# A change to a kernel

A Trainium2 kernel in raw Bass. Each change is traced through the code before it is run; then its result is given, and at the end why.

## The inputs

From the reference program:

~~~python
kernel_name = 'mk_seq_postln_d4_jaxref_r8_6464d3'
~~~

The reference program's inputs, by name, type and shape:

~~~text
L0_attn_x: float32 [1, 1024, 256]
L0_attn_w_project: float32 [768, 256]
L0_attn_w_out: float32 [256, 256]
L0_ffn_w_gate: int8 [256, 1024]
L0_ffn_w_up: int8 [256, 1024]
L0_ffn_w_down: int8 [1024, 256]
L0_ffn_s_gate: float32 [1024]
L0_ffn_s_up: float32 [1024]
L0_ffn_s_down: float32 [256]
L1_attn_Wq: float32 [256, 256]
L1_attn_Wk: float32 [256, 64]
L1_attn_Wv: float32 [256, 64]
L1_attn_Wo: float32 [256, 256]
L1_attn_lam: float32 [16]
L1_ffn_gate_weight: float32 [8, 256]
L1_ffn_gate_w: float32 [8, 176, 256]
L1_ffn_up_w: float32 [8, 176, 256]
L1_ffn_down_w: float32 [8, 256, 176]
L1_ffn_sh_gate_w: float32 [352, 256]
L1_ffn_sh_up_w: float32 [352, 256]
L1_ffn_sh_down_w: float32 [256, 352]
L2_attn_w_qkv: float32 [256, 768]
L2_attn_w_out: float32 [256, 256]
L2_ffn_weight: float32 [256, 256]
L2_ffn_bias: float32 [256]
L3_attn_Wq: float32 [256, 256]
L3_attn_Wk: float32 [256, 256]
L3_attn_Wv: float32 [256, 256]
L3_attn_Wo: float32 [256, 256]
L3_ffn_W_up: float32 [1024, 256]
L3_ffn_W_gate: float32 [1024, 256]
L3_ffn_W_down: float32 [256, 1024]
~~~

## The kernel

This version passes the check below. Parts that the changes do not touch are left out, as marked.

~~~python
from contextlib import ExitStack
import numpy as np
import concourse.bass as bass
from concourse import mybir
F32 = mybir.dt.float32
BF16 = mybir.dt.bfloat16
F32R = mybir.dt.float32r
I32 = mybir.dt.int32
I8 = mybir.dt.int8
ALU = mybir.AluOpType
ACT = mybir.ActivationFunctionType
AX = mybir.AxisListType
TOP_BITS = 12
TOP = -(1 << (24 - TOP_BITS))
P = 128
S = 1024
D = 256
NT = S // P
ND = D // P
HALF = 512
TH = HALF // P
NH, HD = 16, 16
HG = 4
NG = NH // HG
STRIP = 32
ROWS = 64
DUP = ROWS // HD
TWO = P // ROWS
Q_HIGH, K_HIGH = (1, 0, 1, 0), (1, 1, 0, 0)
RING = 3
Q_PARTS = (0, 0, 1, 0, 2, 1, 1, 2)
K_PARTS = (0, 1, 0, 2, 0, 1, 2, 1)
SUB = HD // 2
NEG = -1.0e30
LOWEST = -3.0e38
EPS = 1e-5
ONES_PAIR = float(np.array([0x3F803F80], np.uint32).view(np.float32)[0])
KV = 4
WIN = 64
EW = 5
UW = 8
EXPERTS, F_EXP, F_SH = 8, 176, 352
F_MOE = EXPERTS * F_EXP + F_SH
NF_MOE = -(-F_MOE // P)
F = 1024
NF = F // P
NEXP1 = EXPERTS + 1
C_ID, C_TRI, C_MASK = 0, 128, 256
C_WMASK = 768
C_LOW8, C_LOW4, C_CNT, C_FLOOR, C_LAM = 1536, 1600, 1616, 1624, 1632
C_SG, C_SU, C_GW = 1648, 1656, 1664
C_ALL = 1680
# ... lines 53 to 68 left out
def row_selectors():
    r = np.arange(P)[:, None]
    j, copy, d = (x[None, :] for x in np.unravel_index(np.arange(P), (TWO, DUP, HD)))
    own = r % STRIP == j * HD + d
    parts = [own & (np.array(high)[copy] == k) for high in (Q_HIGH, K_HIGH) for k in (1, 0)]
    parts += [np.broadcast_to(r % ROWS // 2 == i, (P, P)) for i in range(TWO)]
    return np.stack(parts, 1).astype(np.float32)
def windowed_selectors():
    r = np.arange(P)[:, None]
    u, group, d = (x[None, :] for x in np.unravel_index(np.arange(P), (2, len(Q_PARTS), SUB)))
    one = [(r % STRIP == x * HD + u * SUB + d) & (np.array(parts)[group] == k)
           for parts in (Q_PARTS, K_PARTS) for k in range(3) for x in range(TWO)]
    bits = np.where(np.stack(one, 1), 0x3F80, 0).astype(np.uint16)
    return np.ascontiguousarray(bits.reshape(P, -1)).view(np.int32)
def expert_selector():
    f = np.arange(NF_MOE * P)
    owner = np.where(f < EXPERTS * F_EXP, f // F_EXP, EXPERTS)
    one = (owner[None, :] == np.arange(NEXP1)[:, None]) & (f < F_MOE)[None, :]
    return np.tile(one, (3, 1)).astype(np.float32)
def rope_tables():
    inv = (1.0 / 10000.0 ** (np.arange(0, HD, 2, dtype=np.float32) / np.float32(HD))).astype(np.float32)
    f = np.arange(S, dtype=np.float32)[None, :] * np.concatenate([inv, inv])[:, None]
    sign = np.where(np.arange(HD) < HD // 2, -1.0, 1.0)[:, None].astype(np.float32)
    t = np.stack([np.cos(f), np.sin(f) * sign], 1).astype(np.float32)
    return np.ascontiguousarray(np.tile(t, (P // HD, 1, 1)))
ATT, WATT, GLU, MOE, BIN, TERN = range(6)
SUBLAYERS = (ATT, GLU, WATT, MOE, ATT, BIN, ATT, TERN)
LAST_ATT = 6
LEAD = 2
E_EXP = NG * 12 * 2
W_E = ND + 12 + 2 * ND
E_USES = {ATT: 8 + 4 * NG + TH + E_EXP + 2 * NG + 8, WATT: W_E, GLU: 2 * NF + 4, MOE: 2 * NF_MOE + 4, BIN: 4, TERN: 2 * NF + 4}
def e_before(s):
    return sum(E_USES[k] for k in SUBLAYERS[:s]) - (ND if s else 0)
def e_chunk(s, i):
    return e_before(s) + i + 1 + (ND if s and i >= LEAD else 0)
OUT_FIRST = {ATT: 1, GLU: 1, WATT: 1, MOE: 1, BIN: 1, TERN: 1}
def halves_out(s):
    first = OUT_FIRST[SUBLAYERS[s]]
    return first, 1 - first
def halves_in(s):
    return halves_out(s - 1) if s else (0, 1)
STAGES = [(0, 0), (0, 1), (1, 1), (2, 1), (3, 1), (3, 0), (2, 0), (1, 0)]
MIXED = [s for s in STAGES if s[1] != STAGES[-1][1]][-1]
STEPS = [(g, qh, kb) for g, qh in STAGES for kb in range(TH * (qh + 1))]
STEP = {step: n for n, step in enumerate(STEPS)}
def span(qh, kb):
    q0 = max(qh * HALF, kb * P)
    return q0, (qh + 1) * HALF - q0
def operands(first, second):
    def build(kind, side, g, half):
        return kind, side, g, half
    early = [build("b", side, 0, first) for side in "qk"] + [build("s", side, 0, first) for side in "qk"] \
        + [build("s", "q", 1, first), ("x1",)] + [build("b", side, 0, second) for side in "qk"] \
        + [build("s", side, 0, second) for side in "qk"] + [build("s", "k", 1, first)]
    late = [("v", k) for k in range(TH)] + [build("s", side, 1, second) for side in "qk"]
    for pair in ((0, 1), (1, 1)):
        late += [build("b", side, 1, pair[0]) for side in "qk"]
        late += [build("s", side, g, pair[0]) for g in (2, 3) for side in "qk"]
    return early + late
LEAN = 600
class Clock:
    SEEN, FREED, SWITCH, TURN = 230, 90, 95, 4 * 112 + 100
    def __init__(self):
        self.pe = self.act = self.pool = 0
        self.dve = 6500
        self.e, self.r = [0, 0], [0, 0, 0]
    def tensor(self, start, cost):
        self.pe = max(self.pe, start) + cost
    def scalar(self, cost):
        self.act = max(self.act, self.pe + self.SEEN) + cost
        self.e = [self.e[1], self.act + self.FREED]
        return self.act + self.FREED
    def vector(self, cost):
        self.dve = max(self.dve, self.pe + self.SEEN) + cost
        self.r = self.r[1:] + [self.dve + self.FREED]
        return self.dve + self.FREED
def attention_plan(s):
    clock, plan, done, bases = Clock(), [], {}, []
    first, second = halves_in(s)
    build = operands(first, second)
    units = [[("max", g, t, c, i) for t in range(qh * TH, (qh + 1) * TH) for c in range(1 + qh) for i in range(TWO)]
             + [("m", g, qh)] for g, qh in STAGES]
    units = [u for stage in units for u in stage]
    exps = [("exp",) + step + (i,) for step in STEPS for i in range(TWO)]
# ... lines 154 to 157 left out
    def columns(item):
        if item[0] == "max":
            return min((item[2] + 1) * P - item[3] * HALF, HALF)
        return span(item[2], item[3])[1]
    def issue(item):
        plan.append(item)
        kind = item[0]
        start = ready(item)
# ... lines 166 to 169 left out
        elif kind == "m":
            clock.dve = max(clock.dve, start) + 650
            done[item] = clock.dve + clock.FREED
            turns.append(("mT",) + item[1:])
        elif kind == "mT":
            clock.tensor(start, clock.TURN)
# ... lines 176 to 183 left out
        elif kind == "pv":
            clock.tensor(start, 2 * clock.SWITCH + 1.675 * columns(item))
            done[item] = clock.pe
            if item[3] == TH * (item[2] + 1) - 1:
                acc = ("acc",) + item[1:3]
                plan.append(acc)
                clock.act = max(clock.act, clock.pe + clock.SEEN) + 540
                done[acc] = clock.act + clock.FREED
                accs.append(("accT",) + item[1:3])
        elif kind == "accT":
            clock.tensor(start, clock.TURN)
            done[item] = clock.vector(620 if s != LAST_ATT else 1300)
            if item[1:] == MIXED:
                out.extend([("outT",)] + [("proj", k) for k in range(TH)] + [("new",)])
        elif kind in ("outT", "new", "x1"):
            for _ in range(ND):
                clock.tensor(max(start, clock.e[0]), clock.TURN)
                done[item] = clock.scalar(560)
        elif kind == "proj":
            clock.tensor(start, 900)
            clock.vector(850)
            if item[1] == TH - 1:
                plan.append(("norm",))
                clock.dve += 4200
                done["norm"] = clock.dve + clock.FREED
        elif kind == "b":
# ... lines 210 to 212 left out
            done[item] = clock.pool + clock.FREED
            bases.append(item)
        elif kind == "s":
            clock.tensor(start, 2 * 230 + clock.SWITCH)
# ... lines 217 to 223 left out
    def wanted(item):
        n = STAGES.index((item[1], item[2] // TH))
        need = [("s", side, item[1], half) for side in "qk" for half in range(item[2] // TH + 1)]
        return need + ([("mT",) + STAGES[n - 2]] if n >= 2 else [])
    def ready(item):
        kind = item[0]
# ... lines 230 to 232 left out
        if kind == "m":
            n = STAGES.index(item[1:])
            return done[("mT",) + STAGES[n - 2]] if n >= 2 else 0
        if kind == "mT":
            n = STAGES.index(item[1:])
            if n >= 2 and (any(x[1:3] == STAGES[n - 2] for x in exps) or any(x[1:3] == STAGES[n - 2] for x in accs + pvs)):
                return None
            return max(done[("m",) + item[1:]], clock.e[0])
# ... lines 241 to 245 left out
        if kind == "pv":
            need = [("exp",) + item[1:] + (i,) for i in range(TWO)] + [("v", item[3] // 2)]
            if item[3] == 0 and STEP[item[1:]]:
                need.append(("acc",) + STEPS[STEP[item[1:]] - 1][:2])
            return None if any(x not in done for x in need) else max(done[x] for x in need)
        if kind == "accT":
            if extra:
                return None
            return max(done[("acc",) + item[1:]], clock.r[0])
        if kind == "outT":
            return done[("accT",) + MIXED]
        if kind == "proj":
            return max(done[("outT",)], clock.r[0])
        if kind == "new":
            return done["norm"]
        if kind == "x1":
            return max(6500, clock.e[0])
        if kind == "b":
            if len(bases) >= RING:
                old = bases[-RING]
                if any(("s", old[1], g, old[3]) not in done for g in (2 * old[2], 2 * old[2] + 1)):
                    return None
            return max(clock.e[0], done.get(("x1",), 0) if item[3] == second else 0)
        if kind == "s":
            return max(clock.e[0], done[("b", item[1], item[2] // 2, item[3])])
        if kind == "v":
            return max(clock.e[0], done[("x1",)])
        if kind == "suffix":
            return None if ("v", TH - 1) not in done else max(clock.r[0], done[("v", TH - 1)])
    while build or units or exps or pvs or turns or accs or out:
        while units and units[0][0] == "m":
            issue(units.pop(0))
        found = []
        for rank, queue in ((-9000, turns), (-200, pvs), (-500, accs), (-400, out), (-300, extra), (None, exps),
                            (None, units), (800, build)):
            if queue:
                at = ready(queue[0])
                if at is not None:
                    if rank is None:
                        rank = (clock.act if queue is exps else clock.dve - LEAN) - max(clock.pe, at)
                    found.append([at, rank, queue])
        if build and found[-1][2] is build:
            need = [x for x in wanted(units[0]) if x[0] == "s"] if units else []
            late = [("v", pvs[0][3] // 2)] if all(("exp",) + pvs[0][1:] + (i,) in done for i in range(TWO)) else []
            if any(x not in done for x in need + late):
                found[-1][1] = -1000
        now = [f for f in found if f[0] <= clock.pe + 30]
        queue = min(now, key=lambda f: f[1])[2] if now else min(found, key=lambda f: f[:2])[2]
        issue(queue.pop(0))
    if s == 4:
        at = plan.index(("accT",) + STAGES[-3])
        plan[at:at] = [("weights", n) for n in range(6)]
    return plan
W_SOON, W_LATE = halves_in(SUBLAYERS.index(WATT))
W_OUT, W_END = halves_out(SUBLAYERS.index(WATT))
W_FIRST = TH * W_OUT
W_HALVES = [(2, W_SOON), (2, W_LATE)] + [(tile, half) for half in (W_OUT, W_END) for tile in range(2)]
T_ORDER = [TH * half + k for half in (W_OUT, W_END) for k in range(TH)]
UNITS = [(t, g) for t in T_ORDER for g in range(NG)]
def windowed_plan():
    def rows(side, groups, half):
        return [("s", side, g, x, half) for g in groups for x in range(TWO)]
    before = [("R", 0), ("x1",), ("R", 1), ("R", 2), ("R", 3)] + rows("k", (0,), W_SOON) + rows("k", (0,), W_LATE) \
        + rows("q", (0, 1), W_OUT) + [("R", 4)] + rows("q", (2, 3), W_OUT) + [("R", 5), ("v",)]
    late = rows("q", range(NG), W_END)
    plan = []
    for k in range(len(UNITS) + 3):
        if k < len(UNITS):
            plan.append(("S", k))
            if k % 2 and late:
                plan.append(late.pop(0))
        else:
            plan.append(("flush", k))
        j = k - 3
        if j >= NG and j % NG == 0:
            plan += [("pv", j // NG - 1), ("acc", j // NG - 1)]
        if j >= 0:
            plan.append(("uT", j))
        if j > NG and j % NG == 1:
            plan.append(("accT", j // NG - 1))
        step = j - NG * TH - 2
        if 0 <= step < 8:
            plan.append([("outT",), ("proj", 0), ("proj", 1), ("proj", 2), ("proj", 3), ("norm", 0), ("norm", 1),
                         ("norm", 2)][step])
    last = NT - 1
    return before, plan + [("pv", last), ("acc", last), ("accT", last)]
PLANS = {s: attention_plan(s) for s, kind in enumerate(SUBLAYERS) if kind == ATT}
W_BEFORE, W_PLAN = windowed_plan()
W_RING = [item for item in W_PLAN if item[0] in ("S", "s")]
def w_banks(item):
    return 2 * (W_RING.index(item) + 1)
def w_tile(item):
    _, side, g, x, half = item
    return W_HALVES.index((2 if side == "k" else g // 2, half))
R_ATT = sum({"max": 2, "accT": 1, "proj": 1}.get(item[0], 0) for item in PLANS[0]) + TH
E_OF = {"b": 1, "v": 1, "s": 1, "mT": 1, "exp": 1, "x1": ND, "outT": ND, "new": ND}
BASES = {s: [item for item in plan if item[0] == "b"] for s, plan in PLANS.items()}
DIAGS = [(g, qh, kb, i) for g, qh in STAGES for kb in range(qh * TH, (qh + 1) * TH) for i in range(2)]
E_BY = {s: {item: sum(E_OF.get(x[0], 0) for x in plan[:n + 1]) for n, item in enumerate(plan)}
        for s, plan in PLANS.items()}
def e_after(s, item):
    plan = PLANS[s]
    return e_before(s) + E_BY[s][item] - (0 if s else ND * (plan.index(item) >= plan.index(("x1",))))
R_GLU = 2 * NF + NT
def uses_of_r(gi):
    n = R_ATT + R_GLU
    for item in W_BEFORE + W_PLAN:
        n += {"R": 2, "v": 1, "uT": 1, "accT": 1, "outT": ND, "proj": 1}.get(item[0], 0)
        if item == ("uT", gi):
            return n
def build(nc, t_in, out):
    with ExitStack() as ctx:
        def sb(name, shape, dt=F32):
            return ctx.enter_context(nc.sbuf_tensor(name, shape, dt))
        def sem(name):
            return ctx.enter_context(nc.semaphore(name))
        with nc.sbuf_tensor("QO", [P, NH * S], BF16) as QO, \
                nc.sbuf_tensor("KO", [P, NH * S], BF16) as KO, \
                nc.sbuf_tensor("PB", [P, 2 * HG * HALF], F32) as PB, \
                nc.sbuf_tensor("parts", [P, 2, 3, S], BF16) as parts, \
                nc.sbuf_tensor("WF", [P, 2 * ND * F_MOE], F32) as WF:
# ... lines 367 to 371 left out
        X = sb("X", [P, NT, D])
        xT = sb("xT", [P, ND, S])
        V = sb("V", [P, NT * NH, STRIP])
        rest = sb("rest", [P, 2, HALF])
        A = sb("A", [P, NT, D])
        acc = sb("acc", [P, 2, HALF])
        WA = [sb(f"WA{i}", [P, ND * 4 * D]) for i in range(2)]
        WB = sb("WB", [P, ND, D])
        biasB = sb("biasB", [P, D])
        sdown = sb("sdown", [P, D])
        cst = sb("cst", [P, C_ALL])
        idb = sb("idb", [P, P], BF16)
        wmaskb = sb("wmaskb", [P, 2, P], BF16)
        ones = sb("ones", [P, P])
        sel_r = sb("sel_r", [P, 3 * TWO, P], F32R)
        ms = sb("ms", [P, 2, HALF], F32R)
        y_f = sb("y_f", [P, 2, HALF])
        junk = sb("junk", [P, 3, HALF], BF16)
        nms_r = sb("nms_r", [P, 2, TH, P], F32R)
        pmx = sb("pmx", [P, 2, 3, NT, HG])
        nm = sb("nm", [P, 2, NT, HG])
        em = sb("em", [P, 2, NT, HG])
        rc = sb("rc", [P, 2, HALF // STRIP])
        stats = sb("stats", [P, NT, 6])
        mv = sb("mv", [P, NT, 2])
        lnv = sb("lnv", [P, 4, TH])
        wm = sb("wm", [P, 6, NT, EXPERTS])
        wmx = sb("wmx", [P, NT, NEXP1])
        wp = sb("wp", [P, NT, 3, NEXP1], BF16)
        tern = sb("tern", [P, 24])
        r12 = sb("r12", [P, NT, NH, 2])
        nm2 = sb("nm2", [P, 4, HG])
        cc = sb("cc", [P, 4, 2, HG])
        q_op = QO[:, :].rearrange("p (h n) -> p h n", h=NH)
        qd, kd = (t[:, :].rearrange("p (g n) -> p g n", g=NH // TWO) for t in (QO_r, KO_r))
        base = parts_r[:, :].rearrange("p (r k n) -> p r k n", r=RING, k=2)
        tri = cst[:, C_MASK:C_MASK + HALF]
        kw_op = KO[:, 0:KV * (WIN + S)].rearrange("p (h n) -> p h n", h=KV)
        q_two = QO[:, :].rearrange("p (g i x n) -> p g x i n", g=NG, i=TWO, x=TWO)
        k_two = KO[:, 0:KV * (WIN + S)].rearrange("p (i x n) -> p x i n", i=TWO, x=TWO)
# ... lines 412 to 445 left out
        def w_att(s, lo, n):
            w = {0: 0, 2: 1, 4: 0, 6: 1}[s]
            width = 4 * D if s != 2 else 960
            v = WA[w][:, 0:ND * width].rearrange("p (c n) -> p c n", c=ND)
            return v[:, :, lo:lo + n]
        bank = [ctx.enter_context(nc.psum_tensor(f"bank{i}", [P, HALF], F32)) for i in range(3)]
        pair = [ctx.enter_context(nc.psum_tensor(f"pair{i}", [P, 2, HALF], F32)) for i in range(2)]
        pvb = ctx.enter_context(nc.psum_tensor("pvb", [P, HALF], F32))
        r_full, r_free = sem("r_full"), sem("r_free")
        e_full, e_free = sem("e_full"), sem("e_free")
        dve_step = sem("dve_step")
# ... lines 457 to 468 left out
        mp_ready = sem("mp_ready")
# ... lines 470 to 473 left out
        em_ready = sem("em_ready")
# ... lines 475 to 495 left out
        def a_of(s):
            return {0: 0, 4: 1, 6: 2}[s]
# ... lines 498 to 501 left out
        def _(sp):
            def load(dst, src, s):
                sp.dma_start(dst, src).then_inc(s, 16)
# ... lines 505 to 516 left out
            for s in range(len(SUBLAYERS)):
# ... lines 518 to 526 left out
                if s == 4:
                    sp.wait_ge(mp_ready, len(STAGES) + 2)
                    load(WF[:, 0:2 * ND * F + NF * D], t_in["tern_w"], ld_tern)
                if SUBLAYERS[s] == WATT:
# ... lines 531 to 549 left out
        def _(pool):
            steps = 0
            def step(ins):
                nonlocal steps
                steps += 1
                ins.then_inc(pool_step, 1)
                pool.wait_ge(pool_step, steps)
            def blank_v(n):
                step(pool.memset(V[:, :, :], 0.0))
                pool.memset(V[:, :, HD:HD + 1], 1.0).then_inc(v_blank, 1)
                pool.wait_ge(v_blank, n)
            def last_bits(s):
                for i in range(2 * NF):
                    n = 2 * NF * int(s > 1) + i
                    pool.wait_ge(h_first, n + 1)
                    pool.tensor_tensor(hid_k[i // NF][:, 1, i % NF, :], rest[:, i % 2, :], acc[:, i % 2, :], ALU.subtract)\
                        .then_inc(h_last, 1)
            def causal_half(s, item):
                _, g, qh, kb, i = item
                pool.wait_ge(e_free, e_after(s, item))
                p2 = pb[:, STEP[g, qh, kb] % 2, 2 * i:2 * i + 2, 0:P]
                pool.affine_select(p2, p2, pattern=[[0, 2], [1, P]], compare_op=ALU.is_ge, fill=0.0, base=0,
                                   channel_multiplier=-1).then_inc(causal, 1)
            def low_part(s, n, item):
                pool.wait_ge(e_free, e_after(s, item))
                pool.tensor_tensor(base[:, n % RING, 1, :], y_f[:, n % 2, :], base[:, n % RING, 0, :].bitcast(F32),
                                   ALU.subtract).then_inc(low_ready, 1)
            def ternary():
                for k, w, w_r in ternary_pieces:
                    step(pool.tensor_scalar(tt[:, :], w, tern[:, 6 + k:7 + k], 1.0, ALU.is_gt, ALU.mult))
                    yield
                    step(pool.tensor_scalar(w, w, tern[:, 9 + k:10 + k], 1.0, ALU.is_lt, ALU.mult))
                    yield
                    step(pool.tensor_tensor(w_r, w, tt[:, :], ALU.subtract))
                    yield
                pool.memset(tt[:, 0:1], 0.0).then_inc(tern_ready, 1)
            def attention(s, between):
                n = len(STAGES) * a_of(s)
                for item in PLANS[s]:
                    if item[0] == "b":
                        low_part(s, n, item)
                        n += 1
                        if n == len(STAGES) + 2 and s == 4:
                            pool.wait_ge(xn_ready, NT * s)
                            blank_v(3)
# ... lines 595 to 612 left out
            def lowest(i):
                tile, half = W_HALVES[i]
                rows = P if tile < 2 else KV * HD
                pool.wait_ge(w_mid, i + 1)
                pool.tensor_tensor(piece[0:rows, i % 4, 2, :], w_buf[i % 2][0:rows, 1, :], piece[0:rows, i % 4, 1, :],
                                   ALU.subtract).then_inc(w_lo, 1)
# ... lines 619 to 643 left out
        def _(act):
            e_used = 0
            def e_slot():
                nonlocal e_used
                e_used += 1
                act.wait_ge(e_full, e_used)
                return pair[(e_used - 1) % 2]
            def copy_transposed(half):
                for c in range(ND):
                    ps = e_slot()
                    act.activation(xT[:, c, half * HALF:(half + 1) * HALF], ps[:, 0, :], ACT.Copy).then_inc(e_free, 1)
            def cast_constants():
                act.wait_ge(ld_cst, 16)
                act.activation(idb[:, :], idf, ACT.Copy).then_inc(cast_ready, 1)
                act.activation(wmaskb[:, :, :], cst[:, C_WMASK:C_WMASK + 2 * P].rearrange("p (k n) -> p k n", k=2), ACT.Copy)\
                    .then_inc(cast_ready, 1)
            def attention(s):
                scale = 1.0 / 32 if s == LAST_ATT else 0.25
                a = a_of(s)
                n_acc = ACC0[s]
                n_base = len(STAGES) * a
                if s == 0:
                    act.wait_ge(ld_pick, 16)
# ... lines 667 to 670 left out
                for item in PLANS[s]:
                    if item == ("x1",):
                        if s:
                            copy_transposed(halves_in(s)[1])
                        else:
                            cast_constants()
                    if item[0] == "b":
                        ps = e_slot()[:, 0, :]
                        if n_base >= 2:
                            act.wait_ge(low_ready, n_base - 1)
                        act.activation(y_f[:, n_base % 2, :], ps, ACT.Copy)
                        act.activation(base[:, n_base % RING, 0, :], ps, ACT.Copy).then_inc(e_free, 1)
                        n_base += 1
                    if item[0] == "s":
                        _, side, g, half = item
                        to = qd if side == "q" else kd
                        act.activation(to[:, TWO * g:TWO * g + TWO, half * HALF:(half + 1) * HALF], e_slot()[:, :, :],
                                       ACT.Copy).then_inc(e_free, 1)
                    if item[0] == "mT":
                        _, g, qh = item
                        n = len(STAGES) * a + STAGES.index((g, qh))
                        if s == LAST_ATT:
                            ts = slice(qh * TH, (qh + 1) * TH)
                            act.wait_ge(mp_ready, n + 1)
                            act.activation(em[:, n % 2, ts, :], nm[:, n % 2, ts, :], ACT.Exp, scale=scale)\
                                .then_inc(em_ready, 1)
                        act.activation(ms[:, n % 2, :], e_slot()[:, 0, :], ACT.Copy).then_inc(e_free, 1)
                    if item[0] == "exp":
                        _, g, qh, kb, i = item
                        st = STEP[g, qh, kb]
                        n = span(qh, kb)[1]
                        if s == st == i == 0:
                            act.wait_ge(glu_ready, 2)
                        if st >= 2 and i == 0:
                            act.wait_ge(pv_done, PV0[s] + st - 1)
                        ps = e_slot()
                        act.activation(pb[:, st % 2, 2 * i:2 * i + 2, 0:n], ps[:, :, 0:n], ACT.Exp, scale=scale)\
                            .then_inc(e_free, 1)
                    if item[0] == "acc":
                        _, g, qh = item
                        act.wait_ge(pv_done, PV0[s] + STEP[g, qh, TH * (qh + 1) - 1] + 1)
                        act.activation(acc[:, n_acc % 2, :], pvb[:, :], ACT.Copy).then_inc(acc_ready, 1)
                        n_acc += 1
# ... lines 714 to 722 left out
            def windowed(s):
                n_acc = ACC0[s]
                def highest(i):
                    rows = P if W_HALVES[i][0] < 2 else KV * HD
                    act.wait_ge(w_rows, i + 1)
                    act.activation(piece[0:rows, i % 4, 0, :], w_buf[i % 2][0:rows, 0, :], ACT.Copy).then_inc(w_hi, 1)
                def spread_to(item):
                    _, side, g, x, half = item
                    if side == "q":
                        return q_two[:, g, x, :, half * HALF:(half + 1) * HALF]
                    return k_two[:, x, :, WIN + half * HALF:WIN + (half + 1) * HALF]
                for item in W_BEFORE:
                    if item[0] == "x1":
                        copy_transposed(halves_in(s)[1])
                    if item[0] == "R":
# ... lines 738 to 740 left out
                for item in W_PLAN:
                    if item[0] == "s":
                        n = w_banks(item)
                        act.wait_ge(w_full, n)
                        act.activation(spread_to(item), pair[(n // 2 - 1) % 2][:, :, :], ACT.Copy).then_inc(w_free, 2)
                    if item[0] == "S":
                        k = item[1]
                        t, g = UNITS[k]
                        slot = pair[(w_banks(item) // 2 - 1) % 2]
                        if k >= EW:
                            act.wait_ge(r_full, uses_of_r(k - EW))
                        for z in range(2):
                            act.wait_ge(wmax_ready, 2 * k + z + 1)
                            for hh in range(HG):
                                last = act.activation(ew[k % EW][:, z, hh, :], slot[:, z, hh * P:(hh + 1) * P], ACT.Exp,
                                                      bias=nm2[:, (2 * k + z) % 4, hh:hh + 1],
                                                      accum_out=r12[:, t, g * HG + hh, z:z + 1])
# ... lines 758 to 764 left out
            def ffn(s, nf, gate_scale, n_hid=None):
                def typed(i):
                    act.wait_ge(h_first, n_hid + i + 1)
                    act.activation(hid_k[i // nf][:, 0, i % nf, :], acc[:, i % 2, :], ACT.Copy).then_inc(h_typed, 1)
                for i in range(2 * nf):
                    fc = i % nf
                    rows = P if nf == NF or fc < nf - 1 else F_MOE - P * (nf - 1)
                    ps = e_slot()
                    act.activation(sg[0:rows, i % 4, :], ps[0:rows, 0, :], ACT.Silu, scale=gate_scale(fc))\
                        .then_inc(e_free, 1)
                    if i == LEAD - 1:
                        copy_transposed(halves_in(s)[1])
                        if SUBLAYERS[s] == MOE:
                            act.wait_ge(logit_max, 1)
                            act.activation(wm[:, 1, :, :], wm[:, 0, :, :], ACT.Exp).then_inc(logit_exp, 1)
                            act.wait_ge(ld_sel, 16)
                            act.activation(selb[:, :], selF[:, :], ACT.Copy).then_inc(cast_ready, 1)
# ... lines 782 to 787 left out
            for s in range(len(SUBLAYERS)):
                kind = SUBLAYERS[s]
                if kind == ATT:
                    attention(s)
                elif kind == WATT:
                    windowed(s)
                elif kind == GLU:
                    ffn(s, NF, lambda fc: cst[:, C_SG + fc:C_SG + fc + 1], 0)
                elif kind == MOE:
                    ffn(s, NF_MOE, lambda fc: 1.0)
                elif kind == TERN:
                    ffn(s, NF, lambda fc: tern[:, 12:13], 2 * NF)
                else:
# ... lines 801 to 803 left out
        def _(dve):
            r_used = 0
            steps = 0
            def r_slot():
                nonlocal r_used
                r_used += 1
                dve.wait_ge(r_full, r_used)
                return bank[(r_used - 1) % 3]
            def r_done(ins):
                ins.then_inc(r_free, 1)
            def r_wait():
                dve.wait_ge(r_free, r_used)
            def step(ins):
                nonlocal steps
                steps += 1
                ins.then_inc(dve_step, 1)
                dve.wait_ge(dve_step, steps)
            def split(x, hi, mid, lo, tmp):
                step(dve.tensor_copy(hi, x))
                step(dve.tensor_tensor(tmp, x, hi, ALU.subtract))
                step(dve.tensor_copy(mid, tmp))
                return dve.tensor_tensor(lo, tmp, mid, ALU.subtract)
# ... lines 826 to 840 left out
            def post(s, k):
                half = halves_out(s)[k]
                for t in range(half * TH, (half + 1) * TH):
                    residual(s, t)
                normalise(s, k)
            def normalise(s, k, which=(0, 1, 2)):
                t0 = halves_out(s)[k] * TH
                v, y, w = lnv[:, 0, :], lnv[:, 1, :], lnv[:, 2, :]
                def refine():
                    step(dve.scalar_tensor_tensor(w, y, -0.5, y, ALU.mult, ALU.mult))
                    step(dve.tensor_tensor(w, w, v, ALU.mult))
                    step(dve.scalar_tensor_tensor(y, w, 1.5, y, ALU.add, ALU.mult))
                if 0 in which:
                    for t in range(t0, t0 + TH):
                        last = dve.bn_aggr(mv[:, t, :], stats[:, t, :])
                    step(last)
                    step(dve.tensor_scalar(v, mv[:, t0:t0 + TH, 1], EPS, None, ALU.add))
                    step(dve.tensor_scalar(y.bitcast(I32), v.bitcast(I32), 1, None, ALU.logical_shift_right))
                    step(dve.tensor_scalar(y.bitcast(I32), y.bitcast(I32), -1.0, float(0x5F3759DF), ALU.mult, ALU.add))
# ... lines 860 to 862 left out
                if 2 in which:
                    for t in range(t0, t0 + TH):
                        dve.tensor_scalar(X[:, t, :], X[:, t, :], mv[:, t, 0:1], lnv[:, 1, t - t0:t - t0 + 1],
                                          ALU.subtract, ALU.mult).then_inc(xn_ready, 1)
                    dve.wait_ge(xn_ready, NT * s + TH * (k + 1))
# ... lines 868 to 896 left out
            def down_weights():
                dve.wait_ge(ld_glu, 16 * 3)
                dve.tensor_copy(WF_r[:, 2 * ND * F:2 * ND * F + NF * D], raw[:, 2 * ND * F:2 * ND * F + NF * D])\
                    .then_inc(glu_ready, 1)
            def maximum(b, t, c, j):
                n = min((t + 1) * P - c * HALF, HALF)
                ps = r_slot()
                to = pmx[:, b, c, t, j:j + 1]
                if (t + 1) * P - c * HALF <= HALF:
                    r_done(dve.tensor_tensor_reduce(junk[:, (r_used - 1) % 3, 0:n], ps[:, 0:n], tri[:, HALF - n:HALF], 1.0, LOWEST,
                                                    ALU.add, ALU.max, accum_out=to))
                else:
                    r_done(dve.tensor_reduce(to, ps[:, 0:n], AX.X, ALU.max))
            def attention(s):
# ... lines 911 to 915 left out
                for item in PLANS[s]:
# ... lines 917 to 928 left out
                    if item[0] == "max":
# ... lines 930 to 932 left out
                        for j in range(TWO):
                            maximum(STAGES.index((g, t // TH)) % 2, t, c, TWO * i + j)
                    if item[0] == "m":
                        _, g, qh = item
                        n = STAGES.index((g, qh))
                        b = n % 2
                        ts = slice(qh * TH, (qh + 1) * TH)
                        r_wait()
                        step(dve.tensor_reduce(nm[:, b, ts, :], pmx[:, b, :, ts, :].rearrange("p c t j -> p t j c"),
                                               AX.X, ALU.max, negate=True))
                        if n >= 2:
                            dve.wait_ge(e_free, e_after(s, ("mT",) + STAGES[n - 2]))
                        rows = nms_r[:, n % 2, :, :].rearrange("p t (j x) -> p t j x", j=TWO)[:, :, :, 0:2 * TWO]\
                            .rearrange("p t j (i k) -> p t i j k", k=2)
                        top, low = rows[:, :, :, :, 0], rows[:, :, :, :, 1]
                        m = nm[:, b, ts, :].rearrange("p t (i j) -> p t i j", j=TWO)
                        step(dve.tensor_copy(top, m))
                        dve.tensor_tensor(low, m, top.bitcast(F32), ALU.subtract).then_inc(mp_ready, 1)
                        if (s, n) == (0, 0):
                            down_weights()
                    if item[0] == "accT":
                        _, g, qh = item
                        t0 = qh * TH
                        if s == LAST_ATT:
                            dve.wait_ge(em_ready, STAGES.index((g, qh)) + 1)
                        r_wait()
                        ps = r_slot()[:, :].rearrange("p (t h c) -> p t h c", t=TH, h=HG)
                        o = A[:, t0:t0 + TH, g * HG * HD:(g + 1) * HG * HD].rearrange("p t (h d) -> p t h d", d=HD)
                        den = rc[:, 0, :].rearrange("p (t h) -> p t h", h=HG)
                        inv = rc[:, 1, :].rearrange("p (t h) -> p t h", h=HG)
                        wide = inv.unsqueeze(3).to_broadcast([P, TH, HG, HD])
                        if s != LAST_ATT:
                            step(dve.reciprocal(inv, ps[:, :, :, HD]))
                            r_done(dve.tensor_tensor(o, ps[:, :, :, 0:HD], wide, ALU.mult))
                        else:
                            e = em[:, STAGES.index((g, qh)) % 2, t0:t0 + TH, :]
                            cnt = cst[:, C_CNT + t0:C_CNT + t0 + TH].unsqueeze(2).to_broadcast([P, TH, HG])
                            num = big[:, :].rearrange("p (t h d) -> p t h d", t=TH, h=HG)
                            w = wsuf[:, t0:t0 + TH, g * HG * HD:(g + 1) * HG * HD]\
                                .rearrange("p t (h d) -> p t h d", d=HD)
                            step(dve.tensor_tensor(den, e, cnt, ALU.mult))
                            step(dve.tensor_tensor(den, ps[:, :, :, HD], den, ALU.add))
                            step(dve.reciprocal(inv, den))
                            step(dve.tensor_tensor(num, w, e.unsqueeze(3).to_broadcast([P, TH, HG, HD]), ALU.mult))
                            step(dve.tensor_tensor(num, ps[:, :, :, 0:HD], num, ALU.add))
                            r_done(dve.tensor_tensor(o, num, wide, ALU.mult))
                    if item[0] == "proj":
                        residual(s, TH * halves_out(s)[0] + item[1])
                    if item[0] == "norm":
                        normalise(s, 0)
                if SUBLAYERS[s + 1] in (GLU, TERN):
                    split_x(s + 1, 0)
                post(s, 1)
            def windowed(s):
# ... lines 987 to 1001 left out
                def middle(i):
                    rows = P if W_HALVES[i][0] < 2 else KV * HD
                    dve.wait_ge(w_hi, i + 1)
                    x, left = (w_buf[i % 2][0:rows, k, :] for k in range(2))
                    step(dve.tensor_tensor(left, x, piece[0:rows, i % 4, 0, :], ALU.subtract))
                    dve.tensor_copy(piece[0:rows, i % 4, 1, :], left).then_inc(w_mid, 1)
                def ratio(k):
                    t, g = UNITS[k]
                    b = k % 4
                    heads = slice(g * HG, (g + 1) * HG)
                    if k >= 4:
                        dve.wait_ge(u_ready, k - 3)
                    dve.wait_ge(w_free, w_banks(("S", k)))
                    step(dve.reciprocal(cc[:, b, 0, :], r12[:, t, heads, 1]))
                    dve.tensor_tensor(cc[:, b, 1, :], cc[:, b, 0, :], r12[:, t, heads, 0], ALU.mult).then_inc(ratio_ready, 1)
# ... lines 1017 to 1029 left out
                for item in W_PLAN:
                    if item[0] == "S":
                        k = item[1]
                        n = w_banks(item)
                        for z in range(2):
                            dve.wait_ge(w_full, n - 1 + z)
                            dve.tensor_reduce(nm2[:, (2 * k + z) % 4, :],
                                              pair[(n // 2 - 1) % 2][:, z, :].rearrange("p (h n) -> p h n", h=HG),
                                              AX.X, ALU.max, negate=True).then_inc(wmax_ready, 1)
                    if item[0] in ("S", "flush") and 1 <= item[1] <= len(UNITS):
# ... lines 1040 to 1102 left out
            def copy_weights():
                ps = r_slot()
                r_done(dve.tensor_copy(wT[0:3 * NEXP1, :], ps[0:3 * NEXP1, :].bitcast(BF16)))
            def split_x(s, k):
                which = int(s > 1)
                dve.wait_ge(e_free, e_chunk(s, LEAD) - 1 if k else e_before(s) - ND)
                n = 2 * which + k
                f, fr = x_k[k]
                half = halves_in(s)[k]
                x = xT[:, :, half * HALF:(half + 1) * HALF]
                step(dve.tensor_scalar(f[:, 0].bitcast(I32), x.bitcast(I32), TOP, None, ALU.bitwise_and))
                dve.tensor_tensor(fr[:, 1], x, f[:, 0], ALU.subtract).then_inc(x_rest, 1)
                dve.wait_ge(x_rest, n + 1)
                dve.tensor_copy(fr[:, 0], f[:, 0]).then_inc(x_first, 1)
                dve.wait_ge(x_first, n + 1)
# ... lines 1118 to 1139 left out
                def rows(fc):
                    return P if fc < nf - 1 else F_MOE - P * (nf - 1)
                def gated(i):
                    n = rows(i % nf)
                    ps = r_slot()
                    dve.wait_ge(e_free, e_chunk(s, i))
                    r_done(dve.tensor_tensor(sgu[0:n, i % 3, :], ps[0:n, :], sg[0:n, i % 4, :], ALU.mult))
                def weighted(i):
                    n = rows(i % nf)
                    ps = r_slot()
                    r_done(dve.tensor_tensor(hid[i // nf][0:n, i % nf, :], ps[0:n, :], sgu[0:n, i % 3, :], ALU.mult))
# ... lines 1151 to 1180 left out
        def _(pe):
# ... lines 1182 to 1184 left out
            def r_slot():
                nonlocal r_used
                r_used += 1
                if r_used > 3:
                    pe.wait_ge(r_free, r_used - 3)
                return bank[(r_used - 1) % 3]
            def e_slot():
                nonlocal e_used
                e_used += 1
                if e_used > 2:
                    pe.wait_ge(e_free, e_used - 2)
                return pair[(e_used - 1) % 2]
            def x_ready(half):
                if x_at[half]:
                    pe.wait_ge(e_free, x_at[half])
            def over_width(ps, w, x):
                for c in range(ND):
                    last = pe.matmul(ps, w(c), x(c), start=(c == 0), stop=(c == ND - 1))
                return last
            def transpose_tiles(ps, src, half, c):
                for tt_ in range(TH):
                    last = pe.transpose(ps[:, tt_ * P:(tt_ + 1) * P], src[:, half * TH + tt_, c * P:(c + 1) * P], idf)
                return last
            def transpose_half(src, half):
                for c in range(ND):
                    transpose_tiles(e_slot()[:, 0, :], src, half, c).then_inc(e_full, 1)
            def new_x(s, half):
                pe.wait_ge(xn_ready, NT * s + TH * (halves_out(s).index(half) + 1))
                transpose_half(X, half)
                x_at[half] = e_used
            def project_tile(t, w):
                ps = r_slot()
                over_width(ps[:, 0:D], lambda c: xT[:, c, t * P:(t + 1) * P], lambda c: w[:, c, :]).then_inc(r_full, 1)
            def project_out(s, half, w):
                for t in range(half * TH, (half + 1) * TH):
                    project_tile(t, w)
            def last_half_out(s, w, new_first):
                half = halves_out(s)[1]
                pe.wait_ge(r_free, r_used)
                transpose_half(A, half)
                if new_first:
                    new_x(s, 1 - half)
                pe.wait_ge(e_free, e_used)
                project_out(s, half, w)
            def attention(s):
# ... lines 1230 to 1232 left out
                for item in PLANS[s]:
# ... lines 1234 to 1291 left out
                    if item[0] == "max":
                        _, g, t, c, i = item
                        if (c, t % TH, i) == (0, 0, 0):
                            pe.wait_ge(e_free, max(e_after(s, ("s", side, g, half)) for side in "qk" for half in range(t // TH + 1)))
                        n = min((t + 1) * P - c * HALF, HALF)
                        for j in range(TWO):
# ... lines 1298 to 1317 left out
                    if item[0] == "pv":
# ... lines 1319 to 1325 left out
                        if (g, qh, kb, 1) in DIAGS:
                            pe.wait_ge(causal, len(DIAGS) * a + DIAGS.index((g, qh, kb, 1)) + 1)
                        for j in range(HG):
                            last = pe.matmul(pvb[j * STRIP:(j + 1) * STRIP, q0 - qh * HALF:HALF],
# ... lines 1330 to 1353 left out
                def tile_rows(i):
                    tile, half = W_HALVES[i]
                    rows, at = ((P, (tile * P, D + tile * P)) if tile < 2 else (KV * HD, (2 * D, 2 * D + KV * HD)))
                    x_ready(half)
                    for k in range(2):
                        w = w_att(s, at[k], rows)
                        ps = r_slot()
                        over_width(ps[0:rows, :], lambda c: w[:, c, :],
                                   lambda c: xT[:, c, half * HALF:(half + 1) * HALF]).then_inc(r_full, 1)
                def spread(item, ps):
                    _, side, g, x, half = item
                    at = w_tile(item)
                    pe.wait_ge(w_lo, at + 1)
                    for k in range(3):
                        for i in range(TWO):
                            r0 = ((g % 2 * TWO if side == "q" else 0) + i) * STRIP
                            last = pe.matmul(ps[:, i, :], sel_w[r0:r0 + STRIP, ("q", "k").index(side), k, x, :],
                                             piece[r0:r0 + STRIP, at % 4, k, :], start=(k == 0), stop=(k == 2))
                            if k == 2 and i < TWO - 1:
                                yield last
                    yield last
# ... lines 1375 to 1479 left out
                def down(half):
                    n = NF * (2 * which + half + 1)
                    pe.wait_ge(h_last, n)
                    pe.wait_ge(h_typed, n)
                    for k in range(TH):
                        ps = r_slot()
                        at = k * P
                        for fc in range(NF):
                            for part in range(2):
                                last = pe.matmul(ps[:, 0:D], hid_k[half][:, part, fc, at:at + P], wd_r[:, fc, :],
                                                 start=(fc + part == 0), stop=(fc + part == NF))
                        last.then_inc(r_full, 1)
# ... lines 1492 to 1501 left out
                def rows(fc):
                    return P if fc < nf - 1 else F_MOE - P * (nf - 1)
                def project(ps, side, i):
                    k, fc = divmod(i, nf)
                    half = halves_in(s)[k]
                    n = rows(fc)
                    return over_width(ps[0:n, :], lambda c: gu_moe[:, c, side, fc * P:fc * P + n],
                                      lambda c: xT[:, c, half * HALF:(half + 1) * HALF])
                def gate(i):
                    project(e_slot()[:, 0, :], 0, i).then_inc(e_full, 1)
                def up(i):
                    project(r_slot(), 1, i).then_inc(r_full, 1)
                def weights(i):
                    k, fc = divmod(i, nf)
                    half = halves_in(s)[k]
                    n = rows(fc)
                    pe.matmul(r_slot()[0:n, :], selb[:, fc * P:fc * P + n],
                              wT[0:3 * NEXP1, half * HALF:(half + 1) * HALF], start=True, stop=True).then_inc(r_full, 1)
                def down(k):
                    pe.wait_ge(r_free, r_used)
                    for t in range(TH):
                        ps = r_slot()
                        at = t * P
                        for fc in range(nf):
                            n = rows(fc)
                            last = pe.matmul(ps[:, 0:D], hid[k][0:n, fc, at:at + P], wd_moe[0:n, fc, :],
                                             start=(fc == 0), stop=(fc == nf - 1))
                        last.then_inc(r_full, 1)
# ... lines 1530 to 1588 left out
    def chunks(a):
        return np.ascontiguousarray(a.reshape(-1, P, a.shape[1]).transpose(1, 0, 2))
# ... lines 1591 to 1627 left out
def kernel(**inputs):
    import concourse.bacc as bacc
    from concourse.bass_utils import run_bass_kernel_spmd
    nc = bacc.Bacc("TRN2", target_bir_lowering=False, num_devices=1,
                   dynamic_dma_scratch_size=2048)
    arrays = arrange(inputs)
    t_in = {k: nc.dram_tensor("in_" + k, a.shape, mybir.dt.from_np(a.dtype), kind="ExternalInput").ap()
            for k, a in arrays.items()}
    out = nc.dram_tensor("out", (1, S, D), F32, kind="ExternalOutput").ap()
    build(nc, t_in, out)
    return run_bass_kernel_spmd(nc, [{"in_" + k: a for k, a in arrays.items()}], core_ids=[0]).results[0]["out"]
~~~

## The check

Each version is built for the chip and then run in the instruction-level simulator with its race detector on. The run must end, and the outputs must be finite and agree with the reference within bounds. A version can fail by a data race, a semaphore race, a deadlock, NaN or inf, wrong values, a read of memory that it has not written, or a refusal by the build. The simulator fills memory that was never written with NaN and refuses most reads of bytes that still belong to an earlier tile.

## Change 1, to the kernel above

~~~diff
--- before.py
+++ after.py
@@ -102,13 +102,13 @@
     return sum(E_USES[k] for k in SUBLAYERS[:s]) - (ND if s else 0)
 def e_chunk(s, i):
     return e_before(s) + i + 1 + (ND if s and i >= LEAD else 0)
-OUT_FIRST = {ATT: 1, GLU: 1, WATT: 1, MOE: 1, BIN: 1, TERN: 1}
+OUT_FIRST = {ATT: 0, GLU: 0, WATT: 0, MOE: 0, BIN: 0, TERN: 0}
 def halves_out(s):
     first = OUT_FIRST[SUBLAYERS[s]]
     return first, 1 - first
 def halves_in(s):
     return halves_out(s - 1) if s else (0, 1)
-STAGES = [(0, 0), (0, 1), (1, 1), (2, 1), (3, 1), (3, 0), (2, 0), (1, 0)]
+STAGES = [(0, 0), (1, 0), (2, 0), (3, 0), (0, 1), (1, 1), (2, 1), (3, 1)]
 MIXED = [s for s in STAGES if s[1] != STAGES[-1][1]][-1]
 STEPS = [(g, qh, kb) for g, qh in STAGES for kb in range(TH * (qh + 1))]
 STEP = {step: n for n, step in enumerate(STEPS)}
@@ -118,14 +118,16 @@
 def operands(first, second):
     def build(kind, side, g, half):
         return kind, side, g, half
-    early = [build("b", side, 0, first) for side in "qk"] + [build("s", side, 0, first) for side in "qk"] \
-        + [build("s", "q", 1, first), ("x1",)] + [build("b", side, 0, second) for side in "qk"] \
-        + [build("s", side, 0, second) for side in "qk"] + [build("s", "k", 1, first)]
-    late = [("v", k) for k in range(TH)] + [build("s", side, 1, second) for side in "qk"]
-    for pair in ((0, 1), (1, 1)):
-        late += [build("b", side, 1, pair[0]) for side in "qk"]
-        late += [build("s", side, g, pair[0]) for g in (2, 3) for side in "qk"]
-    return early + late
+    plan = []
+    for half in (first, second):
+        if half == second:
+            plan.append(("x1",))
+        for hi in range(2):
+            plan += [build("b", side, hi, half) for side in "qk"]
+            plan += [build("s", side, g, half) for g in (2 * hi, 2 * hi + 1) for side in "qk"]
+            if hi == 0:
+                plan += [("v", k) for k in (2 * half, 2 * half + 1)]
+    return plan
 LEAN = 600
 class Clock:
     SEEN, FREED, SWITCH, TURN = 230, 90, 95, 4 * 112 + 100
@@ -269,7 +271,7 @@
         if kind == "s":
             return max(clock.e[0], done[("b", item[1], item[2] // 2, item[3])])
         if kind == "v":
-            return max(clock.e[0], done[("x1",)])
+            return max(clock.e[0], done[("x1",)] if item[1] // 2 == second else 0)
         if kind == "suffix":
             return None if ("v", TH - 1) not in done else max(clock.r[0], done[("v", TH - 1)])
     while build or units or exps or pvs or turns or accs or out:
~~~

### Trace

1. The diff, in order.
 - `OUT_FIRST` goes from 1 to 0 for every kind: `halves_out`, `halves_in`, the `W_*` constants, which half of `X`, `A` and `xT` is handled first.
 - `STAGES` becomes all four groups of query half 0, then all four of half 1: parities of `pmx`, `nm`, `nms_r`, `ms`, `em`, plus `STEPS`, `MIXED`, `DIAGS`.
 - `operands` is rebuilt: order of "b", "s", "v", "x1" on PE, ACT and Pool; ring `base`, operands `qd`/`kd`, `V`.
 - `ready("v")`: only tiles of the second half require `x1` in the planner.

2. Counts. "b": 2 halves x 2 pairs x 2 sides = 8; old 4 + 4 = 8. "s": 2 x 2 x 4 = 16; old early 6, late 2 + 8 = 16. "v": `2*half, 2*half+1` gives 0,1,2,3, so `TH` = 4. `x1` occurs once. Steps per group stay 4 + 8 = 12, so `E_EXP` = 96, and there are 8 "mT". `E_USES[ATT]` and `R_ATT` remain true. `PLANS` builds every engine's order, so slot numbers on `pair` and `bank` agree among the engines.

3. Does the `base` ring hold? The order is b q0, b k0, four "s", v0, v1, b q1, b k1, four "s". The fourth base needs `bases[-3]` = q0, whose "s" for g = 0 and 1 came earlier in the same queue. The later bases reuse slots whose "s" are all behind them. `low_ready` on ACT, `n_base - 1`, stays a count of Pool's order. No planner stall: build is one queue with no dependency ahead of itself.

4. Are operands ready for the stages? (0,0) needs s q/k 0 half 0; (1,0) g = 1, and so on. PE's first "max" per stage waits `e_after` of all the "s" for halves up to `t // TH`, computed from the plan. Stage (0,1) at index 4 waits both halves. `("v", kb // 2)`: kb 0..3 need v0, v1; kb 4..7 need v2, v3. v2 is tiles 4 and 5, half 1, and it follows `x1` and b q 0 1. Closed by the queue order.

5. Is the output projection started too soon? `STAGES[-1][1]` = 1, so `MIXED` = (3,0), index 3. When its "accT" is planned, `accs` being first-in first-out, groups 0..3 of `A` half 0 are complete, and `halves_out(s)[0]` = 0 picks the same half. `outT` and `new` overwrite `xT` half 0; every b, s and v of half 0 was needed by (3,0), hence is earlier. Half 1 operands read `xT` half 1, untouched. The trailing `last_half_out` transposes `A` half 1 after the last stage. Both halves agree.

6. Is `pmx` blank where reduced? "m" reduces all three c for its tiles. Query half 0 tiles get only c = 0 from "max". Old half 0 indices 0,5,6,7 have parities 0,1,0,1; new 0,1,2,3 have both too. Half 1 was 1,2,3,4 and is 4..7, both. The set of (parity, half) is the same, so whatever fills the unwritten columns covers the same cells.

7. `nm` is written before "m" waits for `mT` of n-2. Old: n = 1 to 3, 2 to 4 and 5 to 7 hit the same cells. New: 0 to 2, 1 to 3, 4 to 6, 5 to 7. The only ACT reader is the `em` exp of sublayer 6. Does PE observe ACT past `mT(0)` before the last "max" of stage 2? Eight exp slots of stage 0 start after `mT(0)`, and PE's `e_slot` waits `e_used - 2`; two such uses suffice. With 16 stage-1 and stage-2 "max" units and eight exps mixed by rank, this is expected, though the exact plan depends on unprinted `ready` lines.

8. `em` in sublayer 6: ACT writes parity 0, half 0 at `mT(2)`, gated by `mp_ready`; DVE reads the same cells in `accT(0)`. Formerly n = 0 and 2 used different halves. If DVE runs m(2) before `accT(0)`, the gate does not order them. `accT(0)` waits for `extra`, which needs v3, now late. Rough clock: DVE begins at 6500, a half 0 stage of "max" costs about 16 reduces of around 400, so m(0), m(1), m(2) fall near 13000, 19500 and 26000. About 11 of 14 half 0 operands fit before 6500; the remaining ones, `x1`, and eight items to v3 end near 16000 to 18000. Stage 0 exps end near 18500, so `accT(0)` is near 20000, ahead of m(2). Then DVE order plus `mp_ready` orders the write. It closes by estimate, with margin.

9. First trips of sublayer 4: Pool blanks `V` after base n = 10, its second "b", waiting `xn_ready` 32. DVE produces 32 in sublayer 3's post, before its attention. v0 is after the second "b", so PE and ACT can reach the blank. No cycle. `sp` waits `mp_ready` 10, the second "m" of that attention, still before `accT` of `STAGES[-3]` = (1,1), where "weights" goes in.

10. First trips of sublayer 0. Before, every "v" and every pair 1 "b" followed `x1`, where ACT also casts constants. Now v0, v1 and pair 1 of half 0 precede it. Do their weights arrive by then? The PE branches for "b", "v" and "x1", and the early loads, are left out. ACT's `cast_constants` makes `idb` and `wmaskb`; printed attention uses `idf`, `tri` and selectors. The first exp waits `glu_ready` 2, which follows m(0) through `down_weights`; the bytes behind `raw` are not printed either. If `raw` lay over late operand groups, earlier "s" writes would matter; no printed line shows that.

11. Windowed layer: `W_HALVES` = (2,0),(2,1),(0,0),(1,0),(0,1),(1,1); "R",0 reads half 0 before `x1`, "R",1 half 1 after. rows k for both halves and q half 0 precede S 0. `late` takes q half 1 on odd k: eight items by k = 15, and unit 16 is the first tile 4. `outT` at step 0 has j = 18, with tiles 0..3 finished, writing `xT` half 0, which no R reads any more. Tile 0 now opens with the 64-column prefix of `KO`; its filler is left out.

12. Other layers take halves through `halves_in`, `halves_out`, `e_chunk` and `x_at`. `split_x(s + 1, 0)` waits `e_before - ND`, the end of the plan, which includes "new". `DIAGS` and `causal` counts follow the stage order on Pool and PE alike. No operand shape changes, and no allocation grows.

13. Weighing: no printed line produces a failure. The riskiest new access is ACT's `em` write at `mT(2)` against DVE's `accT(0)`, expected to be closed by `act.wait_ge(mp_ready, n + 1)` with DVE in order. Next is the unseen loading of weights used before `x1`. The forecast is a pass, with moderate confidence.

Verdict before the run: it passes the check (chance of passing: 64 in 100).

### Result

The version failed with a data race.

~~~text
RaceCondition: Single-core race (core 0)
READ(em) without proper synchronization with prior op WRITE(em) which is Activation instruction #733, but this READ is only synchronized with Activation instructions through #730.
Prior Instruction I-2353 : ACT Activation wait:S[mp_ready]>=19 out=[dt.float32@em_set:[[64, 128], [1, 16]]] in=[dt.float32@nm_set:[[64, 128], [1, 16]], 0, 0.03125, 0] func=ActivationFunctionType.Exp  update:S[em_ready]++1
Current Instruction I-5371 : DVE TensorTensor wait:S[r_full]>=646 out=[dt.float32@rc_set:[[32, 128], [1, 16]]] in=[dt.float32@em_set:[[64, 128], [1, 16]], dt.float32@cst_set+1616:[[1680, 128], [1, 4], [0, 4]]] op=AluOpType.mult  update:S[dve_step]++1
~~~

## Trying a fix

Step 8 names the hazard, but its estimate fails: ACT's `mp_ready` wait of 19 is 2*8 + 2 + 1, so stage 2 overwrites `em` before DVE's `accT(0)` reads it. ACT must wait for that read. Step 7's `nm` reuse similarly lacks a direct wait; its later wait moves up.

~~~diff
--- before.py
+++ after.py
@@ -475,4 +475,5 @@
         acc_ready = sem("acc_ready")
         em_ready = sem("em_ready")
+        em_read = sem("em_read")
         xn_ready = sem("xn_ready")
         wm_ready = sem("wm_ready")
@@ -695,4 +696,6 @@
                             ts = slice(qh * TH, (qh + 1) * TH)
                             act.wait_ge(mp_ready, n + 1)
+                            if n % len(STAGES) >= 2:
+                                act.wait_ge(em_read, n % len(STAGES) - 1)
                             act.activation(em[:, n % 2, ts, :], nm[:, n % 2, ts, :], ACT.Exp, scale=scale)\
                                 .then_inc(em_ready, 1)
@@ -941,8 +944,8 @@
                         ts = slice(qh * TH, (qh + 1) * TH)
                         r_wait()
+                        if n >= 2:
+                            dve.wait_ge(e_free, e_after(s, ("mT",) + STAGES[n - 2]))
                         step(dve.tensor_reduce(nm[:, b, ts, :], pmx[:, b, :, ts, :].rearrange("p c t j -> p t j c"),
                                                AX.X, ALU.max, negate=True))
-                        if n >= 2:
-                            dve.wait_ge(e_free, e_after(s, ("mT",) + STAGES[n - 2]))
                         rows = nms_r[:, n % 2, :, :].rearrange("p t (j x) -> p t j x", j=TWO)[:, :, :, 0:2 * TWO]\
                             .rearrange("p t j (i k) -> p t i j k", k=2)
@@ -976,5 +979,7 @@
                             step(dve.tensor_tensor(den, ps[:, :, :, HD], den, ALU.add))
                             step(dve.reciprocal(inv, den))
-                            step(dve.tensor_tensor(num, w, e.unsqueeze(3).to_broadcast([P, TH, HG, HD]), ALU.mult))
+                            dve.tensor_tensor(num, w, e.unsqueeze(3).to_broadcast([P, TH, HG, HD]), ALU.mult)\
+                                .then_inc(em_read, 1)
+                            dve.wait_ge(em_read, STAGES.index((g, qh)) + 1)
                             step(dve.tensor_tensor(num, ps[:, :, :, 0:HD], num, ALU.add))
                             r_done(dve.tensor_tensor(o, num, wide, ALU.mult))
~~~

The last reader of `em` in each `accT` now counts `em_read`, and ACT waits for stage n - 2 before reusing the cells. The planner holds `mT` of stage n until `accT` of n - 2 is issued, so the wait points backwards in the plan and should not deadlock. The DVE wait after the multiply still orders `num`. One semaphore is added and no SBUF. A later fault in sublayers 6 or 7, or wrong values, could still be hidden. Chance of passing: 82 in 100.

The patched version passed the check.

The run confirms that the `em_read` handshake closes the `em` race. The patched version passed, but was not run on a chip. It cures the fault and orders more than the reuse needs: from index 2 on, ACT may not write `em` until the "accT" two stages earlier has read, also at indices 4 and 5, which reuse no cells. "ACT must wait" is too strong: separate cells would also serve. The moved `nm` wait was not tested alone, so its need is unproven. That `mT` follows the older "accT" in the plan rests in part on left-out lines, those that fill `pvs`.

## Why change 1 failed

The Trainium skill's big picture decides it: engines run in parallel and synchronise only through semaphores, so a plan position orders no two of them. Before the change, indices 0 and 2 lay in different halves; the pairs that did share cells were likely protected because "accT" preceded the later "m" on DVE. A chip could be harmed: (0,0) could be normalised with (2,0)'s `em`.

The trace in hindsight. Step 8 found the exact pair and dismissed it by a clock estimate: "accT(0) is near 20000, ahead of m(2)". In "About 11 of 14 half 0 operands fit before 6500" the 14 and the 6500 follow from printed lines, but the 11 rests on costs of "b" and "v" that are left out.

The printed planner points the other way. `accT` returns `None` while `extra` is non-empty; `extra` likely holds the suffix, which needs `("v", TH - 1)`, and v3 is now in the second half. `build` ranks 800 and is forced to -1000 only for operands that `wanted` or the next pv needs. Stages (1,0), (2,0) and (3,0) need only half 0 and v0, v1, so they do not force v3, while `ready("m")` asks only for mT(n-2).

Step 8's condition was sound: had accT(0) stood before m(2) in DVE's plan, DVE's order plus `mp_ready` would have ordered the write. The estimate that it stood there was false, and before the patch no wait covered the other order. In the old order indices 1/3, 2/4, 5/7 and also 0/6 shared cells; step 7, which looked only at distance two, does not list 0/6. Step 13 named this access as the riskiest, still rested on step 8, and so wrongly forecast a pass.

To carry over. When a stage order changes, list for each buffer whose slots are reused which stages now share the same cells, and for each reuse find a direct wait, or a chain of waits and engine order, that covers the last read. A planner's estimated time or plan position does not order two engines.
